# A change to a kernel

A Trainium2 kernel in Tile for eight cores. Each change is traced through the code before it is run; then its result is given, and at the end why.

## The inputs

From the reference program:

~~~python
kernel_name = 'mk_adj_ffn_d2_adj_r2_8b69b6'
~~~

The reference program's inputs, by name, type and shape, before any split over the cores:

~~~text
x: bfloat16 [32, 256, 128]
adj: bfloat16 [256, 256]
L0_gnn_bias_in: bfloat16 [256, 128]
L0_gnn_bias_out: bfloat16 [256, 128]
L0_gnn_gate_w_in: bfloat16 [128, 1]
L0_gnn_gate_b_in: bfloat16 [256, 1]
L0_gnn_gate_w_out: bfloat16 [128, 1]
L0_gnn_gate_b_out: bfloat16 [256, 1]
L0_gnn_loop_gate: bfloat16 [128, 1]
L0_ffn_U_i: bfloat16 [128, 128]
L0_ffn_V_i: bfloat16 [128, 128]
L0_ffn_b_i: bfloat16 [128]
L0_ffn_U_f: bfloat16 [128, 128]
L0_ffn_V_f: bfloat16 [128, 128]
L0_ffn_b_f: bfloat16 [128]
L0_ffn_U_c: bfloat16 [128, 128]
L0_ffn_V_c: bfloat16 [128, 128]
L0_ffn_b_c: bfloat16 [128]
L0_ffn_U_o: bfloat16 [128, 128]
L0_ffn_V_o: bfloat16 [128, 128]
L0_ffn_b_o: bfloat16 [128]
L1_gnn_W1: bfloat16 [256, 128]
L1_gnn_b1: bfloat16 [256]
L1_gnn_g1: bfloat16 [256]
L1_gnn_be1: bfloat16 [256]
L1_gnn_W2: bfloat16 [128, 256]
L1_gnn_b2: bfloat16 [128]
L1_gnn_g2: bfloat16 [128]
L1_gnn_be2: bfloat16 [128]
L1_ffn_Wg: bfloat16 [128, 8]
L1_ffn_bg: bfloat16 [8]
L1_ffn_W1: bfloat16 [8, 128, 512]
L1_ffn_b1: bfloat16 [8, 512]
L1_ffn_W2: bfloat16 [8, 512, 128]
L1_ffn_b2: bfloat16 [8, 128]
~~~

## The kernel

This version passes the check below.

~~~python
from contextlib import ExitStack
import concourse.bass as bass
import concourse.tile as tile
from concourse import mybir
from concourse.libnrt import PhysicalAddress, get_dma_mask_from_physical, logical_to_physical_core_id
from concourse.masks import make_identity
F32 = mybir.dt.float32
BF = mybir.dt.bfloat16
U32 = mybir.dt.uint32
ACT = mybir.ActivationFunctionType
ALU = mybir.AluOpType
AX = mybir.AxisListType
BYHAND = {mybir.EngineType.PE, mybir.EngineType.Activation, mybir.EngineType.DVE, mybir.EngineType.Pool}
L = 8
WARM = 20
G = 2
LNEXP = "natural_log_exp_and_others"
ARS = "abs_reciprocal_sqrt_and_small"
def input_shard_spec():
    return {"x": (("core_a", "core_b", "hbm"), None, None)}
def kernel(tc, ins, outs):
    nc = tc.nc
    out = outs[0]
    x = ins["x"]
    K = 256 // L
    N = K * 2
    S2 = L // 2
    groups = [list(range(8))]
    with (
        tc.sbuf_pool(name="cst", bufs=1) as cp,
        tc.sbuf_pool(name="wrk", bufs=3) as wp,
        tc.sbuf_pool(name="bigp", bufs=1) as bp,
    ):
        ident = cp.tile([128, 128], BF, name="ident")
        make_identity(nc, ident[:])
        x_tm = cp.tile([128, 4, 2, 128], BF, name="x_tm")
        adj = cp.tile([128, 2, 256], BF, name="adj")
        w3k = cp.tile([128, 3], BF, name="w3k")
        gbb = cp.tile([128, 2, 2], BF, name="gbb")
        bias = cp.tile([128, 2, 2, 128], BF, name="bias")
        for c, eng in ((0, nc.sync), (1, nc.scalar)):
            eng.dma_start(out=x_tm[:, 2 * c:2 * c + 2].rearrange("p b h d -> p b (h d)"),
                          in_=x[2 * c:2 * c + 2, :, :].rearrange("b (p h) d -> p b (h d)", h=2))
        for i, nm in enumerate(("L0_gnn_gate_w_in", "L0_gnn_gate_w_out", "L0_gnn_loop_gate")):
            nc.sync.dma_start(out=w3k[:, i:i + 1], in_=ins[nm][:, :])
        nc.sync.dma_start(out=adj[:].rearrange("p h m -> p (h m)"), in_=ins["adj"][:, :].rearrange("(p h) m -> p (h m)", h=2))
        for i, nm in enumerate(("L0_gnn_gate_b_in", "L0_gnn_gate_b_out")):
            nc.sync.dma_start(out=gbb[:, i], in_=ins[nm][:, :].rearrange("(p h) o -> p (h o)", h=2))
        for i, nm in enumerate(("L0_gnn_bias_in", "L0_gnn_bias_out")):
            nc.sync.dma_start(out=bias[:, i].rearrange("p h d -> p (h d)"), in_=ins[nm][:, :].rearrange("(p h) d -> p (h d)", h=2))
        Uw = cp.tile([128, 3, 128], BF, name="Uw")
        Vw = cp.tile([128, 3, 128], BF, name="Vw")
        br = cp.tile([128, 128], BF, name="br")
        nc.gpsimd.memset(br[:], 0.0)
        for gi, gn in enumerate("cio"):
            nc.sync.dma_start(out=Uw[:, gi], in_=ins["L0_ffn_U_" + gn][:, :])
        for gi, gn in enumerate("cio"):
            nc.sync.dma_start(out=br[gi:gi + 1], in_=ins["L0_ffn_b_" + gn][:].rearrange("(o p) -> o p", o=1))
        for gi, gn in enumerate("cio"):
            nc.sync.dma_start(out=Vw[:, gi], in_=ins["L0_ffn_V_" + gn][:, :])
        rowB = cp.tile([48, 128], BF, name="rowB")
        for r0, n, ap in (
            (0, 2, ins["L1_gnn_g1"][:].rearrange("(r c) -> r c", c=128)),
            (2, 2, ins["L1_gnn_be1"][:].rearrange("(r c) -> r c", c=128)),
            (4, 1, ins["L1_gnn_g2"][:].rearrange("(r c) -> r c", c=128)),
            (5, 1, ins["L1_gnn_be2"][:].rearrange("(r c) -> r c", c=128)),
            (6, 32, ins["L1_ffn_b1"][:, :].rearrange("e (t c) -> (e t) c", c=128)),
        ):
            nc.sync.dma_start(out=rowB[r0:r0 + n, :], in_=ap)
        w1n = cp.tile([128, 2, 128], BF, name="w1n")
        nc.sync.dma_start(out=w1n[:], in_=ins["L1_gnn_W1"][:, :].rearrange("(h p) d -> p h d", p=128))
        w2n = cp.tile([128, 256], BF, name="w2n")
        nc.sync.dma_start(out=w2n[:], in_=ins["L1_gnn_W2"][:, :])
        wg = cp.tile([128, 8], BF, name="wg")
        nc.sync.dma_start(out=wg[:], in_=ins["L1_ffn_Wg"][:, :])
        bg = cp.tile([128, 8], BF, name="bg")
        nc.sync.dma_start(out=bg[:], in_=ins["L1_ffn_bg"][:].rearrange("(o e) -> o e", o=1).to_broadcast([128, 8]))
        b2r = cp.tile([128, 8, 128], BF, name="b2r")
        ew1 = cp.tile([128, 8, 512], BF, name="ew1")
        ew2 = cp.tile([128, 8, 4, 128], BF, name="ew2")
        for e in range(0, 8, 4):
            nc.sync.dma_start(out=ew1[:, e:e + 4], in_=ins["L1_ffn_W1"][e:e + 4].rearrange("e d h -> d e h"))
            nc.sync.dma_start(out=ew2[:, e:e + 4], in_=ins["L1_ffn_W2"][e:e + 4].rearrange("e (t p) d -> p (e t) d", p=128))
        nc.sync.dma_start(out=b2r[:], in_=ins["L1_ffn_b2"][:, :].rearrange("(o e) d -> o e d", o=1).to_broadcast([128, 8, 128]))
        cmat = cp.tile([128, 128], BF, name="cmat")
        ocol = cp.tile([128, 1], BF, name="ocol")
        nc.vector.memset(ocol[:], 1.0 / 128)
        ones1 = cp.tile([128, 1], BF, name="ones1")
        nc.vector.memset(ones1[:], 1.0)
        neg1 = cp.tile([128, 1], BF, name="neg1")
        nc.vector.memset(neg1[:], -1.0)
        omat = cp.tile([128, 128], BF, name="omat")
        nc.vector.memset(omat[:], 1.0 / 128)
        thr1 = cp.tile([128, 1], BF, name="thr1")
        nc.vector.memset(thr1[:], -(2.0 ** -14))
        epsc = cp.tile([128, 2], F32, name="epsc")
        nc.vector.memset(epsc[:, 0:1], 1e-5)
        nc.vector.memset(epsc[:, 1:2], 1.0)
        nc.scalar.preload_act_table_set(LNEXP)
        mhalf = cp.tile([128, 2], F32, name="mhalf")
        nc.gpsimd.memset(mhalf[:], -0.5)
        def rsq(dst, src):
            nc.scalar.activation(dst, src, ACT.Ln, bias=epsc[:, 0:1])
            nc.scalar.activation(dst, dst, ACT.Exp, scale=-0.5)
        def ars(dst, src):
            return nc.scalar.activation(dst, src, ACT.Abs_reciprocal_sqrt, bias=epsc[:, 0:1])
        x1T = bp.tile([128, 4, 2, 128], BF, name="x1T")
        x2T = bp.tile([128, 4, 2, 128], BF, name="x2T")
        hs = bp.tile([128, G, L, N], BF, name="hs")
        xls = bp.tile([128, G, L, N], BF, name="xls")
        sel = cp.tile([128, 3, N], BF, name="sel")
        nc.gpsimd.tensor_copy(sel[:], ident[:, 0:3].unsqueeze(2).to_broadcast([128, 3, N]))
        colsB = cp.tile([128, 48], F32, name="colsB")
        AhT = cp.tile([128, 2, 256], BF, name="AhT")
        w1T = cp.tile([128, 256], BF, name="w1T")
        w2T = cp.tile([128, 2, 128], BF, name="w2T")
        def spin(ps, n, w=512):
            for _ in range(n):
                nc.tensor.matmul(ps, lhsT=ident[:], rhs=x_tm[:, 0:2].rearrange("p b h d -> p (b h d)")[:, 0:w], start=True, stop=True)
        with tc.psum_pool(name="psL", bufs=1) as pl, ExitStack() as inner:
            stage_a = inner.enter_context(ExitStack())
            pa = stage_a.enter_context(tc.psum_pool(name="psA", bufs=4))
            def pbank(shape, dt=F32):
                return pa.tile(shape, dt, name="pb", tag="pb")
            def xj(t, j):
                return t[:, j // 2, j % 2]
            gsls = [slice(2 * g, 2 * g + 2) for g in range(G)]
            adjT = cp.tile([128, 2, 256], BF, name="adjT")
            adjs = adj[:].rearrange("p h (q r) -> p h r q", r=2)
            xT = bp.tile([128, 8, 128], BF, name="xT")
            w3c = cp.tile([128, 3], BF, name="w3c")
            gb = cp.tile([128, 2, 3], F32, name="gb")
            nc.gpsimd.memset(gb[:], 0.0)
            nc.gpsimd.tensor_copy(gb[:, :, 0], gbb[:, 0])
            nc.gpsimd.tensor_copy(gb[:, :, 1], gbb[:, 1])
            st = wp.tile([128, 8, 6], F32, name="st")
            mv = wp.tile([128, 8, 2], F32, name="mv")
            rstd = wp.tile([128, 8], F32, name="rstd")
            nbias = wp.tile([128, 2, 4], F32, name="nbias")
            xn = bp.tile([128, 4, 2, 128], BF, name="xn")
            zg = [wp.tile([128, 2, 2, 3], F32, name=f"zg{g}") for g in range(G)]
            sg = [wp.tile([128, 2, 2, 3], F32, name=f"sg{g}") for g in range(G)]
            gs = [wp.tile([128, 2, 2], F32, name=f"gs{g}") for g in range(G)]
            x1 = bp.tile([128, 4, 2, 128], BF, name="x1")
            xl = bp.tile([128, 4, 2, 128], BF, name="xl")
            pxt = pbank([128, 8, 128], BF)
            pgp = pbank([128, 3, 32])
            pgs = [pgp[:, 1 + g, 0:16].rearrange("p (q c) -> p q c", c=4) for g in range(G)]
            pw = pgp[:, 0, 0:3]
            def stats(dst, agg, src, g):
                for q in range(4):
                    nc.vector.bn_stats(dst[:, q], xj(src, 4 * g + q))
                for q in range(4):
                    nc.vector.bn_aggr(agg[:, q], dst[:, q])
            def norm_tiles(dst, src, mvx, r, g, qs, eng=nc.vector):
                for q in qs:
                    eng.tensor_scalar(xj(dst, 4 * g + q), xj(src, 4 * g + q), mvx[:, q, 0:1], r[:, q:q + 1], ALU.subtract, ALU.mult)
            def norm_act(dst, src, mvx, r, g, qs):
                for q in qs:
                    nc.scalar.activation(xj(dst, 4 * g + q), xj(src, 4 * g + q), ACT.Identity, bias=nbias[:, g, q:q + 1], scale=r[:, q:q + 1])
            def nb(mvx, r, g):
                nc.vector.scalar_tensor_tensor(nbias[:, g], mvx[:, :, 0], -1.0, r, ALU.mult, ALU.mult)
            def zgate(g):
                nc.vector.tensor_tensor(zg[g][:].rearrange("p b h c -> p (b h) c"), pgs[g][:, :, 0:3],
                                        rstd[:, 4 * g:4 * g + 4].unsqueeze(2).to_broadcast([128, 4, 3]), ALU.mult)
                nc.vector.tensor_tensor(zg[g][:].rearrange("p b h c -> p b (h c)"), zg[g][:].rearrange("p b h c -> p b (h c)"),
                                        gb[:].rearrange("p h c -> p (h c)").unsqueeze(1).to_broadcast([128, 2, 6]), ALU.add)
            def agg_mm(g):
                p = pbank([128, 2, 2, 128])
                for nh in range(2):
                    for mh in range(2):
                        nc.tensor.matmul(p[:, nh], lhsT=adjT[:, mh, nh * 128:(nh + 1) * 128], rhs=xn[:, gsls[g], mh],
                                         start=(mh == 0), stop=(mh == 1))
                return p
            def sv(g, c):
                return sg[g][:, :, :, c].unsqueeze(3).to_broadcast([128, 2, 2, 128])
            def v_in(g, v):
                for b2 in range(2):
                    nc.gpsimd.tensor_tensor(v[:, b2], bias[:, 0], sg[g][:, b2, :, 0].unsqueeze(2).to_broadcast([128, 2, 128]), ALU.mult)
            def v_out(g, v):
                for b2 in range(2):
                    for h in range(2):
                        nc.scalar.activation(v[:, b2, h], bias[:, 1, h], ACT.Copy, scale=sg[g][:, b2, h, 1:2])
            def ln2(g):
                st2 = wp.tile([128, 4, 6], F32, name="st2")
                mv2 = wp.tile([128, 4, 2], F32, name="mv2")
                rstd2 = wp.tile([128, 4], F32, name="rstd2")
                stats(st2[:], mv2[:], x1, g)
                rsq(rstd2[:], mv2[:, :, 1])
                return mv2, rstd2
            def xl_T(b):
                pt = pbank([128, 2, 128], BF)
                for h in range(2):
                    nc.tensor.transpose(pt[:, h], xl[:, b, h], ident[:])
                return pt
            def xl_evac(b, pt, copy):
                copy(xls[:, b // 2].rearrange("p (s h) (k b) -> p b h k s", b=2, h=2)[:, b % 2], pt[:].rearrange("p h (k s) -> p h k s", s=S2))
            hw, hst, cst, d0, d1, so, tos = [], [], [], [], [], [], []
            for g in range(G):
                hw.append([cp.tile([128, N], BF, name=f"hw{g}_{i}") for i in range(2)])
                hst.append(cp.tile([128, N], BF, name=f"hst{g}"))
                cst.append(cp.tile([128, N], F32, name=f"cst{g}"))
                d0.append(cp.tile([128, N, 2], F32, name=f"d0_{g}"))
                d1.append(cp.tile([128, N, 2], F32, name=f"d1_{g}"))
                so.append(cp.tile([128, N, 2], F32, name=f"so_{g}"))
                tos.append([cp.tile([128, N], BF, name=f"to{g}_{i}") for i in range(2)])
                for t in (*hw[g], hst[g], cst[g], d0[g], d1[g], so[g]):
                    nc.gpsimd.memset(t[:], 0.0)
            v = [[wp.tile([128, 2, 2, 128], BF, name=f"v{g}_{i}") for i in range(4)] for g in range(G)]
            order = ExitStack()
            order.enter_context(tc.manual_schedule(engines=BYHAND))
            nc.vector.tensor_scalar(cmat[:], ident[:], -1.0 / 128, None, ALU.add)
            for j in range(8):
                nc.tensor.transpose(pxt[:, j, :], xj(x_tm, j), ident[:])
            nc.tensor.matmul(pw, lhsT=cmat[:], rhs=w3k[:], start=True, stop=True)
            for g in range(G):
                stats(st[:, 4 * g:4 * g + 4], mv[:, 4 * g:4 * g + 4], x_tm, g)
                nc.scalar.copy(xT[:, 4 * g:4 * g + 4], pxt[:, 4 * g:4 * g + 4])
                if g == 0:
                    rsq(rstd[:, 0:4], mv[:, 0:4, 1])
            nc.scalar.copy(w3c[:], pw)
            rsq(rstd[:, 4:8], mv[:, 4:8, 1])
            for g in range(G):
                for q in range(4):
                    nc.tensor.matmul(pgs[g][:, q, 0:3], lhsT=xT[:, 4 * g + q, :], rhs=w3c[:], start=True, stop=True)
            pta = pbank([128, 2, 256], BF)
            for mh in range(2):
                for nh in range(2):
                    nc.tensor.transpose(pta[:, mh, nh * 128:(nh + 1) * 128], adjs[:, nh, mh], ident[:])
            norm_tiles(xn, x_tm, mv[:, 0:4], rstd[:, 0:4], 0, range(3))
            nb(mv[:, 4:8], rstd[:, 4:8], 1)
            zgate(0)
            zgate(1)
            nc.scalar.activation(sg[0][:], zg[0][:], ACT.Exp, scale=-1.0)
            norm_tiles(xn, x_tm, mv[:, 0:4], rstd[:, 0:4], 0, (3,))
            nc.scalar.activation(sg[1][:], zg[1][:], ACT.Exp, scale=-1.0)
            nc.scalar.copy(adjT[:], pta[:])
            norm_act(xn, x_tm, mv[:, 4:8], rstd[:, 4:8], 1, (0,))
            def sgr(g):
                nc.vector.tensor_scalar(sg[g][:], sg[g][:], 1.0, None, ALU.add)
                nc.vector.reciprocal(sg[g][:], sg[g][:])
                nc.vector.tensor_tensor(gs[g][:], sg[g][:, :, :, 0], sg[g][:, :, :, 1], ALU.add)
            sgr(0)
            v_in(0, v[0][0])
            v_out(0, v[0][1])
            ps = [pbank([128, 2, 2, 128])]
            spin(ps[0][:].rearrange("p b h d -> p (b h d)"), 3)
            pav = [agg_mm(0)]
            spin(ps[0][:].rearrange("p b h d -> p (b h d)"), 1)
            for k, i in enumerate((0, 1)):
                nc.tensor.matmul(ps[0][:], lhsT=ident[:], rhs=v[0][i][:], start=(k == 0), stop=True, skip_group_check=True)
            nc.vector.tensor_tensor(v[0][2][:], xn[:, gsls[0]], sv(0, 2), ALU.mult)
            sgr(1)
            norm_tiles(xn, x_tm, mv[:, 4:8], rstd[:, 4:8], 1, (1, 2, 3))
            pav.append(agg_mm(1))
            v_in(1, v[1][0])
            nc.gpsimd.tensor_tensor(v[1][2][:], xn[:, gsls[1]], sv(1, 2), ALU.mult)
            v_out(1, v[1][1])
            for b2 in range(2):
                for h in range(2):
                    nc.vector.scalar_tensor_tensor(v[0][3][:, b2, h], pav[0][:, h, b2], gs[0][:, b2, h:h + 1], v[0][2][:, b2, h], ALU.mult, ALU.add)
            for b2 in range(2):
                for h in range(2):
                    nc.scalar.activation(v[1][3][:, b2, h], pav[1][:, h, b2], ACT.Copy, scale=gs[1][:, b2, h:h + 1])
            ps.append(pbank([128, 2, 2, 128]))
            for b2 in range(2):
                nc.tensor.matmul(ps[0][:, b2], lhsT=ident[:], rhs=v[0][3][:, b2], start=False, stop=True, skip_group_check=True)
            for k, i in enumerate((1, 0, 3, 2)):
                nc.tensor.matmul(ps[1][:], lhsT=ident[:], rhs=v[1][i][:], start=(k == 0), stop=(k == 3))
            def x1_of(g):
                nc.vector.scalar_tensor_tensor(x1[:, gsls[g]], ps[g][:], 0.0, x_tm[:, gsls[g]], ALU.max, ALU.add)
            x1_of(0)
            l0 = ln2(0)
            x1_of(1)
            nb(l0[0], l0[1][:], 0)
            norm_act(xl, x1, *l0, 0, (0, 1))
            l1 = ln2(1)
            nc.scalar.preload_act_table_set("sigmoid_and_others")
            norm_tiles(xl, x1, *l0, 0, (2, 3), nc.gpsimd)
            pt = [xl_T(0), xl_T(1)]
            xl_evac(0, pt[0], nc.vector.tensor_copy)
            norm_tiles(xl, x1, *l1, 1, (3,), nc.gpsimd)
            norm_tiles(xl, x1, *l1, 1, range(3))
            pt += [xl_T(2), xl_T(3)]
            xl_evac(1, pt[1], nc.vector.tensor_copy)
            xl_evac(2, pt[2], nc.vector.tensor_copy)
            xl_evac(3, pt[3], nc.scalar.copy)
            def gx(p, g, s, a):
                pg, pio = p
                nc.tensor.matmul(pg[:, a], lhsT=br[:], rhs=sel[:, 0, a], start=True, stop=True)
                nc.tensor.matmul(pio[:, :, a], lhsT=br[:], rhs=sel[:, 1:3, a], start=True, stop=True)
                for gi, dst in enumerate((pg[:, a], pio[:, 0, a], pio[:, 1, a])):
                    nc.tensor.matmul(dst, lhsT=Uw[:, gi], rhs=xls[:, g, s, 0:N - a.start], start=False, stop=True, skip_group_check=True)
            def gates(p, g, hin, a):
                pg, pio = p
                if hin is not None:
                    for gi, dst in enumerate((pg[:, a], pio[:, 0, a], pio[:, 1, a])):
                        nc.tensor.matmul(dst, lhsT=Vw[:, gi], rhs=hin[:, a], start=False, stop=True, skip_group_check=True)
                nc.scalar.activation(d0[g][:, a, 1], pg[:, a], ACT.Tanh)
                nc.scalar.activation(d1[g][:, a, 0], pio[:, 0, a], ACT.Sigmoid)
                nc.scalar.activation(tos[g][0][:, a], pio[:, 1, a], ACT.Sigmoid)
            def scan(g, st, a):
                nc.vector.tensor_tensor_scan(st[:, a].rearrange("p n t -> p (n t)"), d0[g][:, a].rearrange("p n t -> p (n t)"),
                                             d1[g][:, a].rearrange("p n t -> p (n t)"), 0.0, ALU.mult, ALU.add)
                nc.scalar.activation(tos[g][1][:, a], st[:, a, 1], ACT.Tanh)
            def hout(g, h, a):
                nc.vector.tensor_tensor(h[:, a], tos[g][0][:, a], tos[g][1][:, a], ALU.mult)
            def hcm(g, h, st, a):
                nc.vector.tensor_tensor(d1[g][:, a, 1], h[:, a], st[:, a, 1], ALU.mult)
            def x2_add(eng, b, s0, s1):
                eng.tensor_tensor(
                    x2T[:, b].rearrange("p h (k s) -> p h k s", s=S2)[:, :, :, s0:s1],
                    hs[:, b // 2].rearrange("p (s h) (k b) -> p b h k s", b=2, h=2)[:, b % 2, :, :, s0:s1],
                    x1T[:, b].rearrange("p h (k s) -> p h k s", s=S2)[:, :, :, s0:s1], ALU.add)
            steps = [(-(i // L), i % L) if i < 0 else (0, i) for i in range(-WARM, L)]
            deg = wp.tile([128, 2], F32, name="deg")
            dg = wp.tile([128, 2, 128], BF, name="dg")
            dinv = cp.tile([128, 2], F32, name="dinv")
            An = wp.tile([128, 2, 256], BF, name="An")
            anT = wp.tile([128, 2, 256], F32, name="anT")
            w1r = wp.tile([128, 256], BF, name="w1r")
            g1c = cp.tile([128, 2], F32, name="g1c")
            g1s = cp.tile([128, 2], F32, name="g1s")
            g2n = cp.tile([128, 1], F32, name="g2n")
            cmg = cp.tile([128, 128], F32, name="cmg")
            def prep_pool():
                av = anT[:].rearrange("p h (q r) -> p h r q", r=2)
                for h in range(2):
                    nc.gpsimd.tensor_tensor(dg[:, h], adjs[:, h, h], ident[:], ALU.mult)
                    yield
                nc.gpsimd.tensor_copy(anT[:], adj[:])
                yield
                for h in range(2):
                    nc.gpsimd.tensor_tensor(av[:, h, h], av[:, h, h], ident[:], ALU.add)
                    yield
            def prep():
                for b in range(4):
                    pt = pbank([128, 2, 128], BF)
                    for h in range(2):
                        nc.tensor.transpose(pt[:, h], x1[:, b, h], ident[:])
                    yield
                    nc.scalar.copy(x1T[:, b], pt[:])
                    yield
                pcs = pbank([128, 2])
                for c in range(2):
                    o = pcs[:, c:c + 1]
                    for k in range(2):
                        nc.tensor.matmul(o, lhsT=adjs[:, k, c], rhs=ones1[:], start=(k == 0), stop=False)
                        nc.tensor.matmul(o, lhsT=adjT[:, k, c * 128:(c + 1) * 128], rhs=ones1[:], start=False, stop=False)
                    nc.tensor.matmul(o, lhsT=dg[:, c], rhs=neg1[:], start=False, stop=True)
                yield
                nc.scalar.activation(deg[:], pcs[:], ACT.Identity, bias=epsc[:, 1:2])
                nc.gpsimd.tensor_tensor(dinv[:], deg[:], mhalf[:], ALU.pow)
                yield
                pc2 = pbank([128, 48], BF)
                nc.tensor.transpose(pc2[:, 0:38], rowB[0:38, :], ident[0:38, 0:38])
                yield
                nc.scalar.copy(colsB[:, 0:38], pc2[:, 0:38])
                for h in range(2):
                    nc.gpsimd.tensor_tensor(An[:, h], anT[:, h], dinv[:, h:h + 1].to_broadcast([128, 256]), ALU.mult)
                yield
                pt = pbank([128, 2, 128], BF)
                for h in range(2):
                    nc.tensor.transpose(pt[:, h], w1n[:, h], ident[:])
                yield
                nc.scalar.copy(w1r[:].rearrange("p (h c) -> p h c", h=2), pt[:])
                yield
                pt = pbank([128, 2, 128], BF)
                for h in range(2):
                    nc.tensor.transpose(pt[:, h], w2n[:, h * 128:(h + 1) * 128], ident[:])
                yield
                nc.scalar.copy(w2T[:], pt[:])
                nc.gpsimd.tensor_copy(g1c[:], colsB[:, 0:2])
                nc.gpsimd.tensor_scalar(g1s[:, 0:1], colsB[:, 0:1], -1.0, None, ALU.mult)
                nc.gpsimd.tensor_copy(g1s[:, 1:2], colsB[:, 1:2])
                nc.gpsimd.tensor_scalar(g2n[:], colsB[:, 4:5], -1.0, None, ALU.mult)
                nc.gpsimd.tensor_tensor(cmg[:], cmat[:], colsB[:, 4:5].to_broadcast([128, 128]), ALU.mult)
                yield
                pw1 = pbank([128, 256])
                nc.tensor.matmul(pw1[:], lhsT=cmat[:], rhs=w1r[:], start=True, stop=True)
                yield
                nc.scalar.copy(w1T[:], pw1[:])
                yield
                Ans = An[:].rearrange("p h (q r) -> p h r q", r=2)
                for mh in range(2):
                    pt = pbank([128, 256], BF)
                    for nh in range(2):
                        nc.tensor.transpose(pt[:, nh * 128:(nh + 1) * 128], Ans[:, nh, mh], ident[:])
                    yield
                    nc.scalar.activation(AhT[:, mh], pt[:], ACT.Copy, scale=dinv[:, mh:mh + 1])
                    yield
            stage_a.close()
            pa = inner.enter_context(tc.psum_pool(name="psP", bufs=2))
            psc = inner.enter_context(tc.psum_pool(name="psS", bufs=1))
            sps = [psc.tile([128, N, 2], F32, name=f"sps{g}") for g in range(G)]
            chunks, pool_chunks = prep(), prep_pool()
            pss = [(pl.tile([128, N], F32, name=f"psg{g}"), pl.tile([128, 2, N], F32, name=f"psio{g}")) for g in range(G)]
            adds = [(b, i, i + 1) for i in range(3) for b in range(4)]
            hcur = [None] * G
            for g in range(G):
                gx(pss[g], g, steps[0][1], slice(2 * steps[0][0], N))
            for idx, (q, s) in enumerate(steps):
                last = idx == len(steps) - 1
                a = slice(2 * q, N)
                h = [hs[:, g, s] if q == 0 else (hst[g][:] if idx == WARM - 1 else hw[g][idx % 2][:]) for g in range(G)]
                st = so if last else sps
                for g in range(G):
                    gates(pss[g], g, hcur[g], a)
                if idx >= 5:
                    next(chunks, None)
                psp = pbank([128, 256])
                spin(psp[:], 1, 256)
                for g in range(G):
                    if not last:
                        gx(pss[g], g, steps[idx + 1][1], slice(2 * steps[idx + 1][0], N))
                    scan(g, st[g], a)
                spin(psp[:], 1, 256)
                if idx >= 5:
                    next(chunks, None)
                for g in range(G):
                    hout(g, h[g], a)
                if not last:
                    for g in range(G):
                        hcm(g, h[g], st[g], a)
                    if idx == WARM - 1:
                        for g in range(G):
                            nc.vector.tensor_copy(cst[g][:, a], st[g][:, a, 1])
                    next(pool_chunks, None)
                    for _ in range(4):
                        if adds and adds[0][2] * 2 <= idx - WARM:
                            x2_add(nc.gpsimd, *adds.pop(0))
                hcur = h
            for ad in adds:
                x2_add(nc.gpsimd, *ad)
            for _ in chunks:
                pass
            nc.scalar.preload_act_table_set(ARS)
            order.close()
        def exchange(mine, every):
            with tc.collective(replica_groups=groups, shared_outs=[every], sems=1) as cc:
                (recv,) = cc.sems
                cc.remote_dma_broadcast_einops(every, mine, remote_sem=recv, repeat="R p f -> S p R f")
                cc.wait_inc(recv, 16, acquire=[every])
        acc = bp.tile([128, 8, 128], F32, name="acc")
        x2f = x2T[:].rearrange("p b h q -> p (b h q)")
        t3 = [bp.tile([128, 512], BF, name=f"t3_{c}") for c in range(2)]
        with (
            tc.psum_pool(name="psC", bufs=1) as pd,
            tc.psum_pool(name="psC2", bufs=4) as pc_,
        ):
            h1 = [[pd.tile([128, 2, 256], F32, name=f"h1_{i}{c}") for c in range(2)] for i in range(2)]
            tup = wp.tile([128, 2, 3], F32, name="tup")
            nc.gpsimd.memset(tup[:], 1.0)
            sq = bp.tile([128, 4, 2, 128], BF, name="sq")
            mu2 = wp.tile([128, 2, 8], F32, name="mu2")
            rs2 = wp.tile([128, 8], F32, name="rs2")
            ysb = [bp.tile([128, 2, 256], BF, name=f"ysb{b}") for b in range(4)]
            stb = wp.tile([128, 2, 2, 6], F32, name="stb")
            okf = wp.tile([1, 1], U32, name="okf")
            chk = bp.tile([128, 2, 2, G, N], F32, name="chk")
            chs = bp.tile([128, 2, 2, G, N], BF, name="chs")
            nc.gpsimd.memset(chk[:], 0.0)
            def local_c(s0, check=False):
                for g in range(2):
                    if s0 == S2 - 1:
                        nc.vector.tensor_tensor(
                            x2T[:, 2 * g:2 * g + 2].rearrange("p b h (k s) -> p b h k s", s=S2)[:, :, :, :, s0],
                            hs[:, g].rearrange("p (s h) (k b) -> p b h k s", b=2, h=2)[:, :, :, :, s0],
                            x1T[:, 2 * g:2 * g + 2].rearrange("p b h (k s) -> p b h k s", s=S2)[:, :, :, :, s0], ALU.add)
                    else:
                        for b in (2 * g, 2 * g + 1):
                            x2_add(nc.vector, b, s0, S2)
                for g in range(2):
                    nc.vector.tensor_tensor(sq[:, 2 * g:2 * g + 2], x2T[:, 2 * g:2 * g + 2], x2T[:, 2 * g:2 * g + 2], ALU.mult)
                pv = [h1[1][c][:, 0, 0:8] for c in range(2)]
                pys = []
                def py_mm(b):
                    py = pc_.tile([128, 2, 256], F32, name="py", tag="pb")
                    for h in range(2):
                        nc.tensor.matmul(py[:, h], lhsT=x2T[:, b, h], rhs=w1T[:], start=True, stop=True)
                    pys.append(py)
                def pv_mm(src, i):
                    for j in range(8):
                        nc.tensor.matmul(pv[i][:, j:j + 1], lhsT=src[:, j // 2, j % 2], rhs=ocol[:], start=True, stop=True)
                spin(h1[0][1][:].rearrange("p a c -> p (a c)"), 4)
                pv_mm(x2T, 0)
                py_mm(0)
                pv_mm(sq, 1)
                py_mm(1)
                py_mm(2)
                nc.vector.tensor_copy(mu2[:, 0], pv[0])
                nc.vector.tensor_tensor(mu2[:, 1], mu2[:, 0], mu2[:, 0], ALU.mult)
                nc.vector.tensor_tensor(rs2[:], pv[1], mu2[:, 1], ALU.subtract)
                if check:
                    check_sq2()
                ars(rs2[:], rs2[:])
                py_mm(3)
                if check:
                    pk = check_sum1(h1[1][1][0:1, 0])
                spin(h1[0][1][:].rearrange("p a c -> p (a c)"), 1)
                for b in (0, 2):
                    for h in range(2):
                        nc.vector.tensor_scalar(ysb[b][:, h], pys[b][:, h], rs2[:, 2 * b + h:2 * b + h + 1], None, ALU.mult)
                        nc.scalar.activation(ysb[b + 1][:, h], pys[b + 1][:, h], ACT.Copy, scale=rs2[:, 2 * b + h + 2:2 * b + h + 3])
                if check:
                    check_sum2(pk)
                for c in range(2):
                    for i in range(2):
                        for b in (2 * c, 2 * c + 1):
                            for h in range(2):
                                nc.tensor.matmul(h1[i][c][:, b % 2], lhsT=ysb[b][:, h, i * 128:(i + 1) * 128], rhs=AhT[:, h],
                                                 start=(h == 0), stop=(h == 1))
                        nc.vector.bn_stats(stb[:, i, c], h1[i][c][:])
                if check:
                    spin(pys[0][:].rearrange("p h c -> p (h c)"), 1)
                for i in range(2):
                    nc.vector.bn_aggr(tup[:, i, 1:3], stb[:, i].rearrange("p a c -> p (a c)"))
            def check_sq():
                for g in range(G):
                    nc.gpsimd.tensor_tensor(chk[:, 0, 0, g, 2:N], hs[:, g, L - 1, 0:N - 2], hst[g][:, 2:N], ALU.subtract)
                    nc.gpsimd.tensor_tensor(chk[:, 0, 1, g, 2:N], so[g][:, 0:N - 2, 1], cst[g][:, 2:N], ALU.subtract)
                    nc.gpsimd.tensor_copy(chk[:, 1, 0, g, 2:N], hs[:, g, L - 1, 0:N - 2])
                    nc.gpsimd.tensor_copy(chk[:, 1, 1, g, 2:N], so[g][:, 0:N - 2, 1])
            def check_sq2():
                nc.scalar.activation(chs[:], chk[:], ACT.Square)
            def check_sum1(pk=None):
                if pk is None:
                    pk = pc_.tile([1, 2 * G * N], F32, name="pk", tag="pb")[:]
                nc.tensor.matmul(pk[:], lhsT=ones1[:], rhs=chs[:, 0].rearrange("p a g n -> p (a g n)"), start=True, stop=False)
                nc.tensor.matmul(pk[:], lhsT=thr1[:], rhs=chs[:, 1].rearrange("p a g n -> p (a g n)"), start=False, stop=True)
                return pk
            def check_sum2(pk):
                tot = wp.tile([1, 1], F32, name="tot")
                tj = wp.tile([1, 2 * G * N], F32, name="tj")
                nc.scalar.activation(tj[:], pk[:], ACT.Copy, accum_out=tot[:])
                nc.gpsimd.tensor_scalar(okf[:], tot[:], 0.0, None, ALU.is_le)
            def ok():
                return nc.values_load(okf[0:1, 0:1], min_val=0, max_val=1)
            def repass():
                for g in range(G):
                    nc.gpsimd.tensor_copy(hst[g][:, 2:N], hs[:, g, L - 1, 0:N - 2])
                    nc.gpsimd.tensor_copy(cst[g][:, 2:N], so[g][:, 0:N - 2, 1])
                    nc.gpsimd.tensor_tensor(d1[g][:, :, 1], hst[g][:], cst[g][:], ALU.mult)
                hc = [hst[g][:] for g in range(G)]
                a = slice(0, N)
                for s in range(L):
                    for g in range(G):
                        p = (pc_.tile([128, N], F32, name="psg", tag="pb"), pc_.tile([128, 2, N], F32, name="psio", tag="pb"))
                        gx(p, g, s, a)
                        gates(p, g, hc[g], a)
                        scan(g, so[g], a)
                    hc = [hs[:, g, s, :] for g in range(G)]
                    for g in range(G):
                        hout(g, hc[g], a)
                        if s < L - 1:
                            hcm(g, hc[g], so[g], a)
            check_sq()
            with tc.manual_schedule(engines=BYHAND):
                local_c(S2 - 1, True)
            with tc.If(ok() == 0, preferred_fallthrough_block=False):
                repass()
                check_sq()
                check_sq2()
                check_sum2(check_sum1())
                with tc.If(ok() == 0, preferred_fallthrough_block=False):
                    with tc.For_i(0, K - 1):
                        repass()
                local_c(0)
            order = ExitStack()
            order.enter_context(tc.manual_schedule(engines={mybir.EngineType.PE}))
            warm = wp.tile([128, 1], F32, name="warm")
            ars(warm[:], tup[:, 0, 2:3])
            ev1 = wp.tile([128, 8, 6], F32, name="ev1")
            exchange(tup[:].rearrange("p a c -> p (a c)"), ev1[:])
            mvb = wp.tile([128, 2, 2], F32, name="mvb")
            for i in range(2):
                nc.vector.bn_aggr(mvb[:, i], ev1[:, :, 3 * i:3 * i + 3])
            r1 = wp.tile([128, 2], F32, name="r1")
            mg1 = wp.tile([128, 2], F32, name="mg1")
            sc1 = wp.tile([128, 2], F32, name="sc1")
            sh1 = wp.tile([128, 2], F32, name="sh1")
            ars(r1[:], mvb[:, :, 1])
            nc.vector.tensor_tensor(mg1[:], mvb[:, :, 0], g1s[:], ALU.mult)
            nc.vector.tensor_tensor(sc1[:], r1[:], g1c[:], ALU.mult)
            nc.vector.scalar_tensor_tensor(sh1[:, 0:1], mg1[:, 0:1], r1[:, 0:1], colsB[:, 2:3], ALU.mult, ALU.add)
            nc.vector.scalar_tensor_tensor(sh1[:, 1:2], mg1[:, 1:2], r1[:, 1:2], colsB[:, 3:4], ALU.mult, ALU.subtract)
            hr = [[bp.tile([128, 2, 256], BF, name=f"hr{i}{c}") for c in range(2)] for i in range(2)]
            for c in range(2):
                nc.scalar.activation(hr[0][c][:], h1[0][c][:], ACT.Relu, bias=sh1[:, 0:1], scale=sc1[:, 0:1])
                nc.vector.tensor_scalar(hr[1][c][:], h1[1][c][:], sc1[:, 1:2], sh1[:, 1:2], ALU.mult, ALU.max)
            po = []
            stc = wp.tile([128, 2, 6], F32, name="stc")
            for c in range(2):
                p = pc_.tile([128, 2, 2, 128], F32, name="po", tag="pb")
                for i in range(2):
                    nc.tensor.matmul(p[:], lhsT=w2T[:, i], rhs=hr[i][c][:], start=(i == 0), stop=(i == 1))
                nc.vector.bn_stats(stc[:, c], p[:].rearrange("p b h q -> p (b h q)"))
                po.append(p)
            for c in range(2):
                pa2 = pc_.tile([128, 4, 128], F32, name="pa2", tag="pb")
                for j4 in range(4):
                    nc.tensor.matmul(pa2[:, j4], lhsT=x2f[:, (4 * c + j4) * 128:(4 * c + j4 + 1) * 128], rhs=ident[:],
                                     start=(j4 == 0), stop=True, skip_group_check=True)
                nc.scalar.copy(acc[:, 4 * c:4 * c + 4], pa2[:])
            tu2 = wp.tile([128, 3], F32, name="tu2")
            nc.gpsimd.memset(tu2[:], 1.0)
            nc.vector.bn_aggr(tu2[:, 1:3], stc[:].rearrange("p a c -> p (a c)"))
            ev2 = wp.tile([128, 8, 3], F32, name="ev2")
            exchange(tu2[:], ev2[:])
            poc = [bp.tile([128, 512], BF, name=f"poc{c}") for c in range(2)]
            nm = wp.tile([128, 1], F32, name="nm")
            nc.gpsimd.tensor_scalar(nm[:], tu2[:, 1:2], -1.0, None, ALU.mult)
            nc.vector.tensor_scalar(poc[0][:], po[0][:].rearrange("p b h q -> p (b h q)"), tu2[:, 1:2], None, ALU.subtract)
            nc.scalar.activation(poc[1][:], po[1][:].rearrange("p b h q -> p (b h q)"), ACT.Identity, bias=nm[:])
            mvc = wp.tile([128, 2], F32, name="mvc")
            nc.vector.bn_aggr(mvc[:], ev2[:].rearrange("p a c -> p (a c)"))
            r2 = wp.tile([128, 1], F32, name="r2")
            mg2 = wp.tile([128, 1], F32, name="mg2")
            sc2 = wp.tile([128, 1], F32, name="sc2")
            sh2 = wp.tile([128, 1], F32, name="sh2")
            sh2b = wp.tile([128, 1], BF, name="sh2b")
            cm2 = wp.tile([128, 128], BF, name="cm2")
            ars(r2[:], mvc[:, 1:2])
            nc.vector.scalar_tensor_tensor(mg2[:], mvc[:, 0:1], tu2[:, 1:2], g2n[:], ALU.subtract, ALU.mult)
            nc.vector.scalar_tensor_tensor(sh2b[:], mg2[:], r2[:], colsB[:, 5:6], ALU.mult, ALU.add)
            nc.vector.tensor_scalar(cm2[:], cmg[:], r2[:], None, ALU.mult)
            nc.vector.scalar_tensor_tensor(sh2[:], mg2[:], r2[:], colsB[:, 5:6], ALU.mult, ALU.add)
            nc.vector.tensor_tensor(sc2[:], r2[:], colsB[:, 4:5], ALU.mult)
            for c in range(2):
                nc.vector.tensor_scalar(t3[c][:], poc[c][:], sc2[:], sh2[:], ALU.mult, ALU.add)
        every = [bp.tile([128, 8, 256], BF, name=f"every{b}") for b in range(4)]
        obs = [every[b][:, 0].rearrange("p (j d) -> p j d", j=2) for b in range(4)]
        wd = bp.tile([128, 8, 8], F32, name="wd")
        xn4f = bp.tile([128, 1024], BF, name="xn4")
        with (
            tc.psum_pool(name="psM2", bufs=4) as pm2,
            tc.psum_pool(name="psM", bufs=2) as pm,
            tc.sbuf_pool(name="moe", bufs=3) as mp,
        ):
            accb = bp.tile([128, 8, 128], F32, name="accb")
            tmpb = bp.tile([128, 8, 128], F32, name="tmpb")
            sq2 = bp.tile([128, 1024], BF, name="sq2")
            rs3 = bp.tile([128, 1024], F32, name="rs3")
            iot = cp.tile([128, 8], F32, name="iot")
            nc.gpsimd.iota(iot[:], [[1, 8]], base=0, channel_multiplier=0, allow_small_or_imprecise_dtypes=True)
            def norm():
                pvs = [pm2.tile([128, 512], F32, name="pve", tag="pm2") for _ in range(2)]
                pxs = [pm2.tile([128, 512], F32, name="pxe", tag="pm2") for _ in range(2)]
                for c in range(2):
                    nc.tensor.matmul(pxs[c][:], lhsT=cmat[:], rhs=x2f[:, 512 * c:512 * c + 512], start=True, stop=False)
                spin(pvs[0][:], 2)
                for c in range(2):
                    nc.tensor.matmul(pxs[c][:], lhsT=cmat[:], rhs=sh2b[:].to_broadcast([128, 512]), start=False, stop=False)
                    nc.tensor.matmul(pxs[c][:], lhsT=cm2[:], rhs=poc[c][:], start=False, stop=True)
                nc.scalar.activation(sq2[:, 0:512], pxs[0][:], ACT.Square)
                nc.scalar.activation(sq2[:, 512:1024], pxs[1][:], ACT.Square)
                spin(pvs[0][:], 2)
                for c in range(2):
                    sl = slice(512 * c, 512 * c + 512)
                    nc.tensor.matmul(pvs[c][:], lhsT=omat[:], rhs=sq2[:, sl], start=True, stop=True)
                    la = ars(rs3[:, sl], pvs[c][:])
                    nc.vector.tensor_tensor(xn4f[:, sl], pxs[c][:], rs3[:, sl], ALU.mult)
                with tc.issue_after(la.ins):
                    nc.scalar.preload_act_table_set("gelu_and_others")
                for c in range(2):
                    to_acc(c, t3_fill(c))
            def gating():
                plg = pm2.tile([128, 8, 8], F32, name="plg", tag="pm2")
                for j in range(8):
                    nc.tensor.matmul(plg[:, j], lhsT=xn4f[:, j * 128:(j + 1) * 128], rhs=wg[:], start=True, stop=True)
                lg = wp.tile([128, 8, 8], F32, name="lg")
                nc.vector.tensor_tensor(lg[:], plg[:], bg[:].unsqueeze(1).to_broadcast([128, 8, 8]), ALU.add)
                m8 = wp.tile([128, 8, 8], F32, name="m8")
                i8 = wp.tile([128, 8, 8], U32, name="i8")
                for j in range(8):
                    nc.vector.max(m8[:, j], lg[:, j])
                for j in range(8):
                    nc.vector.max_index(i8[:, j], m8[:, j], lg[:, j])
                if8 = wp.tile([128, 8, 2], F32, name="if8")
                nc.vector.tensor_copy(if8[:], i8[:, :, 0:2])
                w12 = wp.tile([128, 8, 2], F32, name="w12")
                nc.vector.tensor_tensor(w12[:, :, 0], m8[:, :, 0], m8[:, :, 1], ALU.subtract)
                nc.scalar.activation(w12[:, :, 0], w12[:, :, 0], ACT.Tanh, scale=0.5)
                nc.vector.tensor_scalar(w12[:, :, 1], w12[:, :, 0], -0.5, 0.5, ALU.mult, ALU.add)
                nc.vector.tensor_scalar(w12[:, :, 0], w12[:, :, 0], 0.5, 0.5, ALU.mult, ALU.add)
                eq = wp.tile([128, 8, 8], F32, name="eq")
                iob = iot[:].unsqueeze(1).to_broadcast([128, 8, 8])
                for t in range(2):
                    dst = wd if t == 0 else eq
                    nc.vector.tensor_tensor(dst[:], iob, if8[:, :, t].unsqueeze(2).to_broadcast([128, 8, 8]), ALU.is_equal)
                    nc.vector.tensor_tensor(dst[:], dst[:], w12[:, :, t].unsqueeze(2).to_broadcast([128, 8, 8]), ALU.mult)
                nc.vector.tensor_tensor(wd[:], wd[:], eq[:], ALU.add)
                for e in range(4):
                    dst = tmpb if e else accb
                    nc.gpsimd.tensor_tensor(dst[:], b2r[:, e].unsqueeze(1).to_broadcast([128, 8, 128]),
                                            wd[:, :, e].unsqueeze(2).to_broadcast([128, 8, 128]), ALU.mult)
                    if e:
                        nc.gpsimd.tensor_tensor(accb[:], accb[:], tmpb[:], ALU.add)
            b2_left = [(j, e) for e in range(4, 8) for j in range(8)]
            def b2_some(n):
                for j, e in b2_left[:n]:
                    nc.vector.scalar_tensor_tensor(acc[:, j], b2r[:, e], wd[:, j, e:e + 1], acc[:, j], ALU.mult, ALU.add)
                del b2_left[:n]
            def to_acc(c, fill):
                pac = pm2.tile([128, 4, 128], F32, name="pac", tag="pm2")
                fill(pac)
                nc.vector.tensor_tensor(acc[:, c * 4:c * 4 + 4], acc[:, c * 4:c * 4 + 4], pac[:], ALU.add)
            def t3_fill(c):
                def fill(pac):
                    for j4 in range(4):
                        nc.tensor.matmul(pac[:, j4], lhsT=t3[c][:, j4 * 128:(j4 + 1) * 128], rhs=ident[:], start=(j4 == 0), stop=True, skip_group_check=True)
                return fill
            def mm1(e, ts, o, n, hsb):
                p = pm.tile([128, 1024], F32, name="pm1", tag="pm1")
                if e == 0 and ts[0] == 0:
                    spin(p[:, 0:512], 1)
                for i, t in enumerate(ts):
                    for c in range(0, n, 512):
                        w = min(512, n - c)
                        nc.tensor.matmul(p[:, 512 * i + c:512 * i + c + w], lhsT=ew1[:, e, t * 128:(t + 1) * 128],
                                         rhs=xn4f[:, o + c:o + c + w], start=True, stop=True)
                for i, t in enumerate(ts):
                    nc.scalar.activation(hsb[:, t, 0:n], p[:, 512 * i:512 * i + n], ACT.Gelu, bias=colsB[:, 6 + e * 4 + t:7 + e * 4 + t])
            def mm2(e, t, o, n, hsb, p2):
                nj = n // 128
                if t == 0:
                    p2 += [pm2.tile([128, min(4, nj - k), 128], F32, name="pm2", tag="pm2") for k in range(0, nj, 4)]
                for j in range(nj):
                    nc.tensor.matmul(p2[j // 4][:, j % 4], lhsT=hsb[:, t, j * 128:(j + 1) * 128], rhs=ew2[:, e, t],
                                     start=(t == 0 and j % 4 == 0), stop=True, skip_group_check=True)
                for j in range(nj) if t == 3 else ():
                    jj = o // 128 + j
                    dst = obs[jj // 2][:, jj % 2] if e == 7 else acc[:, jj]
                    nc.vector.scalar_tensor_tensor(dst, p2[j // 4][:, j % 4], wd[:, jj, e:e + 1], acc[:, jj], ALU.mult, ALU.add)
            norm()
            work = [(e, 0, 1024) for e in range(5)] + [(e, 0, 768) for e in (5, 6, 7)] + [(e, 768, 256) for e in (5, 6, 7)]
            todo = []
            for e, o, n in work:
                hsb = mp.tile([128, 4, n], BF, name=f"hsb{n}")
                p2 = []
                for t in range(4):
                    if n > 512:
                        mm1(e, (t,), o, n, hsb)
                    elif t % 2 == 0:
                        mm1(e, (t, t + 1), o, n, hsb)
                    if e == 0 and t == 0:
                        gating()
                    if 1 <= e:
                        b2_some(2)
                    if e == 5 and t == 0 and o == 0:
                        nc.gpsimd.tensor_tensor(acc[:], acc[:], accb[:], ALU.add)
                    todo.append((e, t, o, n, hsb, p2))
                    if len(todo) > 2:
                        mm2(*todo.pop(0))
            for m in todo:
                mm2(*m)
            order.close()
        ov = out[:, :, :].rearrange("(r b) (p h) d -> p r b (h d)", r=8, h=2)
        with tc.collective(replica_groups=groups, shared_outs=[t[:, 1:8] for t in every], sems=4) as cc:
            for arm in tc.SwitchCoreId([mybir.EngineType.Pool, mybir.EngineType.SP]):
                rank = arm.logical % 8
                def phys(r):
                    return logical_to_physical_core_id(arm.logical - rank + r, arm.node_id_4, trn_type="TRN2")
                def mask(r):
                    return get_dma_mask_from_physical(phys(r), phys(0))
                if rank == 0:
                    cc.wait_entry_barrier(synchronizes=[])
                    total = sum(mask(r).bit_count() for r in range(1, 8))
                    for b in range(4):
                        cc.wait_inc(cc.sems[b], total, acquire=[every[b][:, 1:8]])
                        nc.sync.dma_start(out=ov[:, :, b], in_=every[b][:])
                else:
                    dst = PhysicalAddress.from_phys(phys(0), node_id=arm.pa.node_id)
                    for b in range(4):
                        cc.remote_dma(every[b][:, rank], every[b][:, 0], remote_sem=cc.sems[b], pid=dst.pnc,
                                      routing_id=arm.pa.rid, dma_engine_mask=mask(rank))
~~~

## The check

Each version is built for the chip and then run in the instruction-level simulator with its race detector on. The run must end, and the outputs must be finite and agree with the reference within bounds. A version can fail by a data race, a semaphore race, a deadlock, NaN or inf, wrong values, a read of memory that it has not written, or a refusal by the build. The simulator fills memory that was never written with NaN and refuses most reads of bytes that still belong to an earlier tile. Tile gives a tile its slot at its first write; tiles of one tag take their slots in the order in which the code first writes them, while other ready work may be reordered; a deadlock over slots is found when the kernel is built. The race detector takes semaphore waits and drains, with what follows from them, as order. Queue order serves between TensorE's matmuls and transposes, except in the row-tile case below; on another engine it does not order a compute instruction's write after an earlier compute instruction's read, whatever the distance. It also counts as data races, when nothing orders them, two engines on one PSUM bank and 32-partition quadrant, reads included; two matmuls from different row tiles of one tiling mode into one bank and quadrant; and two Pool instructions in which different Q7 cores both read or both write the same 16 partitions, the cores being counted from each operand's start partition. A wait on an engine's compute instruction covers its earlier compute instructions. Most reads of SBUF or PSUM bytes last written under another tensor's name are refused, padding included.

## Change 1, to the kernel above

~~~diff
--- before.py
+++ after.py
@@ -96,12 +96,11 @@
         epsc = cp.tile([128, 2], F32, name="epsc")
         nc.vector.memset(epsc[:, 0:1], 1e-5)
         nc.vector.memset(epsc[:, 1:2], 1.0)
-        nc.scalar.preload_act_table_set(LNEXP)
+        nc.scalar.preload_act_table_set("sigmoid_and_others")
         mhalf = cp.tile([128, 2], F32, name="mhalf")
         nc.gpsimd.memset(mhalf[:], -0.5)
         def rsq(dst, src):
-            nc.scalar.activation(dst, src, ACT.Ln, bias=epsc[:, 0:1])
-            nc.scalar.activation(dst, dst, ACT.Exp, scale=-0.5)
+            nc.gpsimd.tensor_scalar(dst, src, 1e-5, -0.5, ALU.add, ALU.pow)
         def ars(dst, src):
             return nc.scalar.activation(dst, src, ACT.Abs_reciprocal_sqrt, bias=epsc[:, 0:1])
         x1T = bp.tile([128, 4, 2, 128], BF, name="x1T")
@@ -231,14 +230,12 @@
             nb(mv[:, 4:8], rstd[:, 4:8], 1)
             zgate(0)
             zgate(1)
-            nc.scalar.activation(sg[0][:], zg[0][:], ACT.Exp, scale=-1.0)
+            nc.scalar.activation(sg[0][:], zg[0][:], ACT.Sigmoid)
             norm_tiles(xn, x_tm, mv[:, 0:4], rstd[:, 0:4], 0, (3,))
-            nc.scalar.activation(sg[1][:], zg[1][:], ACT.Exp, scale=-1.0)
+            nc.scalar.activation(sg[1][:], zg[1][:], ACT.Sigmoid)
             nc.scalar.copy(adjT[:], pta[:])
             norm_act(xn, x_tm, mv[:, 4:8], rstd[:, 4:8], 1, (0,))
             def sgr(g):
-                nc.vector.tensor_scalar(sg[g][:], sg[g][:], 1.0, None, ALU.add)
-                nc.vector.reciprocal(sg[g][:], sg[g][:])
                 nc.vector.tensor_tensor(gs[g][:], sg[g][:, :, :, 0], sg[g][:, :, :, 1], ALU.add)
             sgr(0)
             v_in(0, v[0][0])
@@ -275,7 +272,6 @@
             nb(l0[0], l0[1][:], 0)
             norm_act(xl, x1, *l0, 0, (0, 1))
             l1 = ln2(1)
-            nc.scalar.preload_act_table_set("sigmoid_and_others")
             norm_tiles(xl, x1, *l0, 0, (2, 3), nc.gpsimd)
             pt = [xl_T(0), xl_T(1)]
             xl_evac(0, pt[0], nc.vector.tensor_copy)
~~~

### Trace

1. The hunks in order.
 - Hunk 1a: the start-up preload of `LNEXP` becomes `"sigmoid_and_others"`.
 - Hunk 1b: `rsq` stops using ScalarE Ln and Exp. It becomes one Pool `tensor_scalar(dst, src, 1e-5, -0.5, ALU.add, ALU.pow)` over `rstd`/`mv` and `rstd2`/`mv2`.
 - Hunk 2: `sg[0]` and `sg[1]` come from `ACT.Sigmoid` of `zg`, without scale. The `+1` and the `reciprocal` in `sgr` go.
 - Hunk 3: the mid-kernel preload of `"sigmoid_and_others"` goes.

2. Operands of the new `rsq`. The four calls are `rsq(rstd[:, 0:4], mv[:, 0:4, 1])`, the same for 4:8, and `rsq(rstd2[:], mv2[:, :, 1])` twice. Both sides are [128,4] F32, and `mv`, `rstd`, `mv2`, `rstd2` are all in the SBUF pool `wp`, so the Pool engine's lack of a PSUM port does not matter. The source step is 8 bytes. Both scalars are immediates. Is `pow` legal on Pool? The kernel already has `nc.gpsimd.tensor_tensor(dinv[:], deg[:], mhalf[:], ALU.pow)` and two-operand Pool `tensor_scalar` calls in `norm_tiles`. The Trainium skill does not say whether `tensor_scalar` takes `pow` there; no printed line forbids it, so this stays a residual risk.

3. Values of `rsq`. The old result was exp(-0.5·ln(var + 1e-5)), with `epsc[:, 0:1]` = 1e-5. The new one is (var + 1e-5)^-0.5. The order is add first, then pow, with the tensor as base. For var = 1 both give about 0.999995. The variance from `bn_aggr` is non-negative, so the base is at least about 1e-5 and no NaN arises.

4. Who writes before the reads? For g=0, `stats` writes `mv[:, 0:4]` on VectorE, then Pool writes `rstd[:, 0:4]`, and `norm_tiles` and `zgate(0)` read it on VectorE. `mv[:, 4:8]` is written at g=1 before the second `rsq`. `nb` reads `rstd[:, 4:8]` on VectorE and `norm_act` reads it as `scale` on ScalarE. All are tile accesses, so the framework emits the semaphores from the tracked dependencies; moving the writer to Pool turns old ScalarE edges into Pool edges. The old in-place second activation disappears with its own edge.

5. Could the hand order now form a cycle, since `BYHAND` includes Pool? Pool's printed order is: rsq g0, rsq g1, `v_in(0)`, `v_in(1)`, `v[1][2]`, rsq of `ln2(0)`, rsq of `ln2(1)`, `norm_tiles(xl, ..., 0, (2, 3))`, then the `(3,)` tile of g=1. Each one waits only on work written earlier in the text. `ln2(1)` needs `x1_of(1)`, which needs `ps[1]`, whose inputs `v[1][0]` and `v[1][2]` are Pool work earlier than that rsq. Every edge points backwards in program order, so there is no cycle.

6. Q7 cores: all new operands start at partition 0, so core k serves the same 16 partitions for reads and writes. The later Pool `norm_tiles` reads `rstd2` from partitions its own core wrote, and the tracked dependency covers it too.

7. Sigmoid algebra. Old: exp(-z), +1, reciprocal gives 1/(1+exp(-z)). New: Sigmoid(z). The scale of -1 is correctly dropped, and both middle lines go, so no second reciprocal is applied. `gs` = sg0 + sg1 is unchanged. `zg` is fully written by `zgate`, all three columns, with `gb` column 2 zero from the memset. Readers of `sg`: `v_in` (Pool), `v_out` (ScalarE scale), `sv` (VectorE and Pool), `gs`. Each now depends on ScalarE's write, an ordinary tracked edge. `v_out` reads the same engine's output as `scale`, which does need a semaphore since queue order is not visibility; the read-after-write tracking supplies it.

8. Table sets. Does any Ln or Exp remain? Ln and Exp appeared only in `rsq` and the two `sg` lines, and all are replaced. Before the scan ScalarE now runs copy, Identity, Copy and Sigmoid, then Tanh and Sigmoid. The Trainium skill's ScalarE page puts the cheap functions in every set and tanh beside sigmoid. So the removed preload has nothing to switch. It produced no data, and no wait for a buffer rested on it. The later `ARS` preload remains.

9. Slots: `st2`, `mv2`, `rstd2` have two allocations each over `bufs=3`; no PSUM tag order changes. `epsc` is still read by `ars` and `deg`, and `mhalf` by `dinv`.

10. Weighing: no race, cycle, uninitialised read or value error was found. The riskiest new access is the Pool write of `rstd`, read by VectorE and ScalarE; dependency tracking on `rstd` closes it. The remaining doubt is the build's view of `pow` in a Pool `tensor_scalar`. The forecast is that the version passes.

Verdict before the run: it passes the check (chance of passing: 88 in 100).

### Result

The version was refused by the build.

~~~text
AssertionError: tensor_scalar on nc.gpsimd: op0=add and op1=pow must each be one of bypass, add, subtract, mult, max, min, is_equal, is_gt, is_ge, is_le, is_lt, the Pool engine's TENSOR_SCALAR op set (neuron-cc: NCC_IXCG966 "Instruction engine check failed (Pool)"; a bit-vector op pair is a Vector-engine-only form there, NCC_IBIR766). not_equal and the bit-vector ops run on nc.vector.tensor_scalar; divide, pow, mod and abs_max on neither engine's tensor_scalar
~~~

## Trying a fix

The message refuses a `tensor_scalar` on `nc.gpsimd` whose op0 is `add` and op1 is `pow`. Change 1's new body of `rsq` is the only printed line with that pair. `add` is in the Pool list; `pow` is not, and the message excludes it from VectorE's `tensor_scalar` too. Step 2 raised the doubt, but its precedents do not settle it: `dinv` uses `pow` in a `tensor_tensor`, while Pool's `norm_tiles` uses `subtract` and `mult`. A repair must supply (var + 1e-5)^-0.5 without Ln or Exp, so the table switch stays removed. An `add` in `tensor_scalar`, then `pow` in `tensor_tensor` against `mhalf`, does so on the engine that the change chose. The other printed Pool `tensor_scalar` calls use only listed ops.

~~~diff
--- before.py
+++ after.py
@@ -101,5 +101,6 @@
         nc.gpsimd.memset(mhalf[:], -0.5)
         def rsq(dst, src):
-            nc.gpsimd.tensor_scalar(dst, src, 1e-5, -0.5, ALU.add, ALU.pow)
+            nc.gpsimd.tensor_scalar(dst, src, 1e-5, None, ALU.add)
+            nc.gpsimd.tensor_tensor(dst, dst, mhalf[:, 0:1].to_broadcast([128, 4]), ALU.pow)
         def ars(dst, src):
             return nc.scalar.activation(dst, src, ACT.Abs_reciprocal_sqrt, bias=epsc[:, 0:1])
~~~

Both forms already occur in the kernel, and all four calls pass [128, 4] operands, which the broadcast matches. `mhalf` is filled before the first use. The new Pool read of `dst` after a Pool write is a tracked dependency, starts at partition 0 and points backwards in the hand order. No slot or PSUM bank is added. What remains is a fault later in the build or run that the refusal hid, which looks unlikely. Chance of passing: 90 in 100.

The patched version passed the check.

The run confirms the repair for the check: the build accepts the split `rsq`, and the patched version, not run on a chip, agrees with the reference. The patch cures the fault and keeps the change's aim. It gives up the single instruction: each of the four calls now issues two on Pool, with a width fixed at four columns. The code shows no other place to mend.

## Why change 1 failed

An operation is legal for a particular instruction on a particular engine: a Pool `tensor_scalar` takes only the ops of its own set, and `pow` is outside it. The message is the source of that rule. Before the change these lines were safe because ScalarE formed the power with `ACT.Ln` and `ACT.Exp`, so `rsq` issued no Pool instruction.

On a chip. The build refuses this version, so no program exists and nothing reaches a chip.

The trace in hindsight. Step 2 asked the right question, "Is `pow` legal on Pool?", but did not settle it. It offered precedents as if legality carried over from one instruction form to another, and let "no printed line forbids it" leave a residual risk. Step 10 kept that doubt but forecast a pass, and the forecast is false.

A printed sign was there: the kernel fills `mhalf`, a whole tile of -0.5, and uses it only to feed `pow` as a tensor operand for `dinv`, where an immediate would have been simpler. That hints at the restriction without proving it; the op list appears only in the message.

The value check of step 3 and the absence of Ln and Exp in step 8 hold. The arguments of steps 4 and 5 could not be tested on the refused version. The patched version, with two Pool instructions in each `rsq`, was built and run without a race or a deadlock.

To carry over. When a change moves arithmetic to another instruction or engine, check each op against the set allowed for that instruction on that engine. The message allows `pow` in neither Pool's nor VectorE's `tensor_scalar`, and `pow` in a Pool `tensor_tensor` elsewhere in the kernel says nothing for `tensor_scalar`.
